# A change to a kernel

A Trainium2 kernel in raw Bass. Each change is traced through the code before it is run; then its result is given, and at the end why.

## The inputs

From the reference program:

~~~python
kernel_name = 'mk_prb_d1_jaxref_r4_9d34b8'
_drawn_inputs = setup_inputs
def setup_inputs(seed: int=0):
    np.random.seed(seed)
    _w = jnp.asarray
    def _L0_attn_setup():
        import jax, jax.numpy as jnp
        import numpy as np
        B, L, C, H, W = (4, 1024, 256, 16, 128)
        D = C // H
        STRIDE = W // 2
        def _local_attention(x, w_qkv, b_qkv, w_out, b_out):
            b, l, c = x.shape
            pad = -l % W
            x = jnp.pad(x, ((0, 0), (0, pad), (0, 0)))
            lp = l + pad
            qkv = (x @ w_qkv + b_qkv).reshape(b, lp, 3, H, D).transpose(2, 0, 3, 1, 4)
            q, k, v = (qkv[0], qkv[1], qkv[2])
            nw = (lp - W) // STRIDE + 1
            idx = jnp.arange(nw)[:, None] * STRIDE + jnp.arange(W)[None, :]
            qw = q[:, :, idx, :]
            kw = k[:, :, idx, :]
            vw = v[:, :, idx, :]
            scores = jnp.einsum('bhnqd,bhnkd->bhnqk', qw, kw) / jnp.sqrt(jnp.float32(D))
            probs = jax.nn.softmax(scores, axis=-1)
            ow = jnp.einsum('bhnqk,bhnkd->bhnqd', probs, vw)
            o = ow.transpose(0, 2, 3, 1, 4).reshape(b, nw * W, c)
            o = o @ w_out + b_out
            return o[:, :l, :]
        key = jax.random.key(seed)
        k0, k1, k2 = jax.random.split(key, 3)
        s = 0.02
        return {'x': jax.random.normal(k0, (B, L, C), jnp.float32), 'w_qkv': jax.random.normal(k1, (C, 3 * C), jnp.float32) * s, 'b_qkv': jnp.zeros((3 * C,), jnp.float32), 'w_out': jax.random.normal(k2, (C, C), jnp.float32) * s, 'b_out': jnp.zeros((C,), jnp.float32)}
    _L0_attn_in = _L0_attn_setup()
    def _L0_ffn_setup():
        import jax, jax.numpy as jnp
        import numpy as np
        TOP_K = 2
        key = jax.random.key(seed)
        k1, k2, k3, k4 = jax.random.split(key, 4)
        B, T, D, H, E = (2, 512, 256, 512, 8)
        x = jax.random.normal(k1, (B, T, D), dtype=jnp.float32)
        w12 = jax.random.normal(k2, (E, 2 * H, D), dtype=jnp.float32) * D ** (-0.5)
        w3 = jax.random.normal(k3, (E, D, H), dtype=jnp.float32) * H ** (-0.5)
        gate_w = jax.random.normal(k4, (E, D), dtype=jnp.float32) * D ** (-0.5)
        return {'x': x, 'w12': w12, 'w3': w3, 'gate_w': gate_w}
    _L0_ffn_in = _L0_ffn_setup()
    _d = {'L0_attn_x': _L0_attn_in['x'], 'L0_attn_w_qkv': _L0_attn_in['w_qkv'], 'L0_attn_b_qkv': _L0_attn_in['b_qkv'], 'L0_attn_w_out': _L0_attn_in['w_out'], 'L0_attn_b_out': _L0_attn_in['b_out'], 'L0_ffn_w12': _L0_ffn_in['w12'], 'L0_ffn_w3': _L0_ffn_in['w3'], 'L0_ffn_gate_w': _L0_ffn_in['gate_w']}
    _x0 = _d['L0_attn_x']
    _d['L0_attn_x'] = jax.random.normal(jax.random.fold_in(jax.random.key(seed), 1), (8, 512, 256), dtype=_x0.dtype)
    del _x0
    return _d
def setup_inputs(seed=0):
    import zlib
    import numpy as np
    out = dict(_drawn_inputs(seed))
    spreads = {'L0_attn_b_qkv': (0.0, 0.285), 'L0_attn_b_out': (0.0, 0.1)}
    factors = {'L0_attn_w_qkv': 7.014}
    for name, (base, spread) in spreads.items():
        noise = np.random.default_rng([zlib.crc32(name.encode()), seed]).standard_normal(out[name].shape)
        drawn = base * np.exp(spread * noise) if base else spread * noise
        out[name] = jnp.asarray(drawn.astype(out[name].dtype))
    for name, factor in factors.items():
        out[name] = (out[name] * factor).astype(out[name].dtype)
    return out
~~~

## The kernel

This version passes the check below. Parts that the changes do not touch are left out, as marked.

~~~python
from contextlib import ExitStack
import concourse.bass as bass
from concourse import mybir
F32 = mybir.dt.float32
BF16 = mybir.dt.bfloat16
F32R = mybir.dt.float32r
I32 = mybir.dt.int32
U32 = mybir.dt.uint32
ALU = mybir.AluOpType
ACT = mybir.ActivationFunctionType
AX_X = mybir.AxisListType.X
AX_XY = mybir.AxisListType.XY
P = 128
B, L, D = 8, 512, 256
NC_D = D // P
TB = L // P
NT = B * TB
H, HD = 16, 16
WIN, STRIDE = 128, 64
NWIN = L // WIN
SPAN = STRIDE * (NWIN - 1) + WIN
HH = H // 2
UNITS = 2 * NWIN
HQ = HH // 2
SCALE = float(HD) ** -0.5
E, FH = 8, 512
FC = FH // P
# ... lines 28 to 34 left out
EARLY = 4
FIRST_EXPERTS = 1
LATE = 6
LAST = B - 1
EXACT_UP = 4
DOWN_ORDER = (3, 0, 1, 2, 6, 7, 5, 4)
DOWN_AT = (0, 1, 4, 6, 8)
BY_DVE_ALONE = 2
EXTRA = 4
OWN = EXTRA + 1
LATER_AT = ((0, 1, 1, 2), (1, 1, 1, 2), (1, 1, 1, 2), (2, 2, 2, 0))
SCATTERS = (4,) + (5,) * 13 + (2,)
WU, WD = NC_D * 2 * FH, FC * D
WE = WU + WD
EPS = 1e-5
BANK = 512
FAR = -3.0e38
ROUND = 1.5 * 2.0 ** 23
GROUPS = ((0, 3), (3, 2), (5, 1))
NLEV = 6
STK = NLEV * HD
DEEP = STK + 2 * HH
BLOCKS = (0, 2, 1, 3)
CHUNKS = 4
NPART = 3
# ... lines 60 to 65 stand in the diff
    def add(self, k=1):
        self.n += k
        return self.n
    def now(self, less=0):
        return self.n - less
def wait_some(eng, sem, value):
    if not (isinstance(value, int) and value == 0):
        eng.wait_ge(sem, value)
def layer(nc, x, wqkv, bqk, bv, wout, bout, gate, wexp, out):
    with ExitStack() as ctx:
        def sb(name, shape, dt=F32):
            return ctx.enter_context(nc.sbuf_tensor(name, shape, dt))
        def shared(name, shape, dt):
            with nc.sbuf_tensor(name, shape, dt) as buffer:
                return buffer
        def sem(name):
            return ctx.enter_context(nc.semaphore(name))
        xs_dram = nc.dram_tensor("xs_scratch", (SLOT_TILES * P, ROW), F32, kind="Internal").ap()
        ys_dram = nc.dram_tensor("ys_scratch", (DUMP_ROW + PADS, D), F32, kind="Internal").ap()
        pd_dram = nc.dram_tensor("parts_scratch", (B, 2, 2, NLEV, P, SPAN), BF16, kind="Internal").ap()
        xt_dram = nc.dram_tensor("xt_scratch", (B, P, NC_D, SPAN), F32, kind="Internal").ap()
        rows_dram = nc.dram_tensor("rows_scratch", (EXTRA * L, D), F32, kind="Internal").ap()
# ... lines 88 to 96 left out
        stack = H * SPAN // 2
        DOWN_HIGH = shared_behind(stack, "DOWN_HIGH", [P, E, FC * D], F32R)
        QALL = sb("QS", [P, 2, H, SPAN], BF16)
        QS = QALL[0:STK]
        BETWEEN = sb("BETWEEN", [P, E * FC * D - 2 * stack])
        at = 3 * FC * D - stack
        XOUT = BETWEEN[:, at:at + 2 * TB * D].rearrange("p (b n d) -> p b n d", b=2, n=TB)
        DENS = BETWEEN[:, at + 2 * TB * D:at + (2 * TB + 1) * D]
        KS = sb("KS", [DEEP, 2, H, SPAN], BF16)[:, ::-1]
        HOT = sb("HOT", [DEEP, HH], BF16)[STK:DEEP]
        EJ = sb("EJ", [1, XS_TILES], I32)[:]
        XTS = shared("XTS", [P, 2, 2, NC_D, P], F32R)
        HTS = shared_behind(4 * D, "HTS", [P, 2, FC, P], F32R)
        WORK = sb("WORK", [P, 4928])
        VW = sb("VW", [P, NWIN, HH, 3 * HD])
        WQKV = sb("WQKV", [P, NC_D, 3 * D])
# ... lines 113 to 119 left out
        SMALL = sb("SMALL", [P, 4 + HH])
        BQK, MNEG = SMALL[:, 0:4], SMALL[:, 4:4 + HH]
        MH = sb("MH", [P, 2, 2 * HH], BF16)
# ... lines 123 to 125 left out
        nq = 4 * SPAN // 2
        PARTS = WORK[:, 0:NPART * nq].bitcast(BF16).rearrange("p (l k t) -> p l k t", l=NPART, k=4)
        at = NPART * nq
        REST = WORK[:, at:at + SPAN]
        at += SPAN
        XNT = WORK[:, at:at + NC_D * SPAN].rearrange("p (c t) -> p c t", c=NC_D)
        at += NC_D * SPAN
        PT = WORK[:, at:at + 4 * BANK].rearrange("p (r n) -> p r n", r=4)
        assert at + 4 * BANK <= 4928
        at = 0
        def work(n):
            nonlocal at
            at += n
            assert at <= 4928
            return WORK[:, at - n:at]
# ... lines 141 to 143 left out
        assert at <= NPART * nq + SPAN
        at = NPART * nq + 3 * SPAN + 2 * BANK
        HID = work(2 * FH).rearrange("p (b n) -> p b n", b=2)
        YS = (SIDE[:], OTS[:].rearrange("p c n -> p (c n)"))
        at = 0
        def temp(n, dt=F32):
            nonlocal at
            at += n
            assert at <= E * WE
            v = WALL[:, at - n:at]
            return v if dt == F32 else v.bitcast(dt)
        at = EARLY * WE
# ... lines 156 to 169 left out
        assert at <= LATE * WE
        at = LATE * WE
        OH1, OH2, RANK, SLOT, PICK = (temp(NT * E).rearrange("p (t e) -> p t e", e=E) for _ in range(5))
        TOT, INC, EXC, RMASK = (temp(NT * E) for _ in range(4))
# ... lines 174 to 190 left out
        spare = QALL[:, 1].rearrange("p h t -> p (h t)")[:, 0:2 * n].bitcast(F32)
# ... lines 192 to 195 left out
        def values_of(n):
            return VW[:, n].rearrange("p h (k d) -> p k h d", k=3)[:, 0:3:2]
        def values_in(bk):
            return bk.rearrange("p (k h d) -> p k h d", k=2, d=HD)
# ... lines 200 to 202 left out
        PS = ctx.enter_context(nc.psum_tensor("PS", [P, 8 * BANK], F32))
        def bank(k, n=1):
# ... lines 205 to 208 left out
        O_BANK, T_BANK, W_BANK, R_BANK = bank(4), bank(5), bank(6), bank(7)
        SHIFT_ROW = T_BANK[STK:DEEP, 0:P // 2].bitcast(BF16)
        TOK_BANK = (bank(5), bank(6))
        FIRST_BANK = (bank(2), bank(3), bank(0), bank(1))
        FIRST_VALUES = (bank(4), bank(7))
# ... lines 214 to 218 left out
        consts_in = sem("consts_in")
        consts_made = sem("consts_made")
        var_ready = sem("var_ready")
        std_ready = sem("std_ready")
        xn_ready = sem("xn_ready")
        tok_full, tok_free = sem("tok_full"), sem("tok_free")
        first_full = sem("first_full")
        values_taken = sem("values_taken")
        temps_done = sem("temps_done")
        xt_out = [None] + [sem(f"xt_out{b}") for b in range(1, B)]
        gates_full, gates_taken = sem("gates_full"), sem("gates_taken")
        xnt_in = sem("xnt_in")
        bv_ready = sem("bv_ready")
        hot_made = sem("hot_made")
        mask_ready = sem("mask_ready")
        ranks_full, ranks_taken = sem("ranks_full"), sem("ranks_taken")
        gap_ready = sem("gap_ready")
        e2_ready = sem("e2_ready")
        bases_ready = sem("bases_ready")
        early_done = sem("early_done")
        pads_ready, pads_out = sem("pads_ready"), sem("pads_out")
# ... lines 240 to 246 stand in the diff
        o_full, o_free = sem("o_full"), sem("o_free")
        sides_ready, recip_ready, turned_ready = sem("sides_ready"), sem("recip_ready"), sem("turned_ready")
        own_scaled, later_scaled = sem("own_scaled"), sem("later_scaled")
        own_ready, later_ready = sem("own_ready"), sem("later_ready")
        r_full, r_free = sem("r_full"), sem("r_free")
        part0_ready = sem("part0_ready")
        parts_ready = sem("parts_ready")
        parts_out = [sem(f"parts_out{blk}") for blk in range(4)]
        stack_in = [[sem(f"stack_in{par}_{half}") for half in range(2)] for par in range(2)]
        scored = sem("scored")
        weights_in = sem("weights_in")
        phase_done = sem("phase_done")
        y_stored = sem("y_stored")
        xs_in = [sem("xs_in0"), sem("xs_in1")]
        xt_full, xt_high, xt_free = sem("xt_full"), sem("xt_high"), sem("xt_free")
        rows_out = [sem(f"rows_out{b}") for b in range(EXTRA)]
        high_ready = [sem("high_ready0"), sem("high_ready1")]
        low_ready = [sem("low_ready0"), sem("low_ready1")]
        h1_full, silu_ready = sem("h1_full"), sem("silu_ready")
        h2_full, hid_done = sem("h2_full"), sem("hid_done")
        ht_full, ht_high, ht_free = sem("ht_full"), sem("ht_high"), sem("ht_free")
# ... lines 268 to 277 left out
        def counts():
            return {k: Count() for k in ("T", "W", "S", "ST", "O", "R", "PV", "NB", "QK")}
# ... lines 280 to 282 left out
        def weights_of(eng, j, half):
            at = eng.value_load(EJ[0:1, bass.ds(j, 1)], min_val=0, max_val=E - 1) * WE
            return WALL[:, bass.ds(at, 2 * NC_D * FH)].rearrange("p (c h n) -> p c h n", c=NC_D, h=2)[:, :, half, :]
# ... lines 286 to 294 left out
        def _(sp):
            xv = x.rearrange("(t p) d -> p t d", p=P)
            for g in range(4):
                sp.dma_start(XN[:, 8 * g:8 * g + 8, :], xv[:, 8 * g:8 * g + 8, :]).then_inc(x_in[g], 16)
            def store_xt(src):
                sp.wait_ge(tok_free, 2 * src + 2)
                sp.dma_start(xt_dram[src], XT[src][:, :, 0:SPAN]).then_inc(xt_out[src], 16)
            def outs(nb, half):
                for n in (2 * half, 2 * half + 1):
                    blk = BLOCKS[n]
                    sp.wait_ge(parts_ready, nb * 4 + n + 1)
                    to = pd_dram[nb, blk // 2, blk % 2].rearrange("l p t -> p l t")
                    if blk < 2:
                        for l, (row, rows) in enumerate(GROUPS):
                            sp.dma_start(to[:, row:row + rows, :],
                                         PARTS[:, l:l + 1, blk, :].to_broadcast([P, rows, SPAN])
                                         ).then_inc(parts_out[blk], 16)
                    else:
                        sp.dma_start(to[:, 0:NPART, :], PARTS[:, :, blk, :]).then_inc(parts_out[blk], 16)
            def backs(nb, par, half):
                for blk in BLOCKS[2 * half:2 * half + 2]:
                    of = pd_dram[nb, blk // 2, half].rearrange("l (d h) t -> (l d) (h t)", h=HH)
                    sp.wait_ge(parts_out[blk], PARTS_OUT[blk // 2] * (nb + 1))
                    stack = (QS, KS)[blk // 2][0:STK, par, half * HH:(half + 1) * HH]
                    if blk < 2:
                        sp.dma_start(stack, of).then_inc(stack_in[par][half], 16)
                    else:
                        for row, rows in GROUPS:
                            sp.dma_start(stack[HD * row:HD * (row + rows)], of[0:HD * rows]
                                         ).then_inc(stack_in[par][half], 16)
            outs(0, 0)
            outs(0, 1)
            backs(0, 0, 0)
            backs(0, 0, 1)
            store_xt(1)
            store_xt(2)
# ... lines 331 to 337 stand in the diff
            for src in range(4, B - 1):
                store_xt(src)
            store_xt(B - 1)
            for src in range(2, B):
                sp.wait_ge(xt_out[src], 16)
            rv = rows_dram.rearrange("(t p) d -> p t d", p=P)
            ov = out.rearrange("(t p) d -> p t d", p=P)
            def load_experts(first, last):
                for e in range(first, last):
                    n = WE // CHUNKS
                    for c in range(CHUNKS):
                        w = slice(e * WE + c * n, e * WE + (c + 1) * n)
                        sp.dma_start(WALL[:, w], wexp[:, w]).then_inc(weights_in if e < LATE else late_in, 16)
            yv = ys_dram[0:DUMP_ROW].rearrange("(k t p) d -> p t k d", k=2, p=P)
            def rest(b):
                t = slice(b * TB, (b + 1) * TB)
                sp.dma_start(XR[:, t, :], xv[:, t, :]).then_inc(rest_in[b], 16)
                for k in range(2):
                    sp.dma_start(YG[:, t, k, :], yv[:, t, k, :]).then_inc(rest_in[b], 16)
            def rows_back(b):
                t = slice(b * TB, (b + 1) * TB)
                sp.wait_ge(rows_out[b], 16)
                sp.dma_start(XN[:, t, :], rv[:, t, :]).then_inc(rows_in[b], 16)
                rest(b)
            def begin(b):
                if b:
                    sp.wait_ge(probs_ready, 2 * UNITS * b + 2)
# ... lines 365 to 367 left out
            def send(b):
                sp.wait_ge(r_free, b * NWIN + (NWIN + 1))
                t = slice(b * TB, (b + 1) * TB)
                sp.dma_start(ov[:, t, :], XN[:, t, :]).then_inc(out_done, 16)
            def keep(b):
                sp.wait_ge(r_free, (b + 1) * NWIN + 1)
                sp.dma_start(rv[:, b * TB:(b + 1) * TB, :], XOUT[:, b % 2]).then_inc(rows_out[b], 16)
            begin(0)
            load_experts(FIRST_EXPERTS, EARLY - 1)
            sp.wait_ge(early_done, 1)
            load_tokens(1)
            load_experts(EARLY - 1, LATE)
            for b in range(1, EXTRA):
# ... lines 381 to 383 left out
                if b == 2:
                    sp.wait_ge(temps_done, 1)
                    sp.wait_ge(pads_out, 16 * PAD_TILES)
                    load_experts(LATE, E)
            keep(EXTRA - 1)
            sp.wait_ge(firsts_out, 16 * NT)
            sp.wait_ge(seconds_out, 16 * NT)
            sp.wait_ge(pads_out, 16 * PAD_TILES)
            xsv = xs_dram.rearrange("(j p) d -> j p d", p=P)
            for j in range(XS_TILES):
                if j > 1:
                    sp.wait_ge(xt_full, j - 1)
                    sp.wait_ge(ids_taken, j - 1)
                sp.dma_start(XS[:, j % 2, :], xsv[min(j, SLOT_TILES - 1)]).then_inc(xs_in[j % 2], 16)
            sp.wait_ge(y_stored, 1)
            rows_back(0)
            sp.dma_start(KS[STK:DEEP, 1], KS[STK:DEEP, 0]).then_inc(hot_back, 16)
            def send_later(src):
                sp.wait_ge(later_ready, (src + 1) * TB)
                t = slice(src * TB, (src + 1) * TB)
                sp.dma_start(ov[:, t, :], XR[:, t, :]).then_inc(out_done, 16)
# ... lines 405 to 420 left out
            for n in range(NWIN):
                sp.wait_ge(r_free, LAST * NWIN + n + 2)
                t = LAST * TB + n
                sp.dma_start(ov[:, t, :], XN[:, t, :]).then_inc(out_done, 16)
            sp.wait_ge(out_done, 16 * (B - 1 + NWIN))
        @block.gpsimd
        def _(pool):
# ... lines 428 to 441 left out
            for part in range(2):
                one(pool.affine_select(out=HOT, in_=HOT, compare_op=ALU.not_equal, fill=1.0, base=-HH * part,
                                       pattern=[[-1, HH]], channel_multiplier=1))
# ... lines 445 to 473 left out
            def combine(t, first, ready):
# ... lines 475 to 477 left out
                pool.tensor_tensor(out=total, in0=total, in1=YG[:, t, 1, :], op=ALU.add).then_inc(ready, 1)
# ... lines 479 to 482 left out
            def later(i):
# ... lines 484 to 488 left out
                else:
                    pool.wait_ge(r_free, src * NWIN + n + 2)
                combine(i, XN[:, i, :], later_ready)
            def find_slots():
# ... lines 493 to 495 left out
                for k, one_hot in enumerate((OH1, OH2)):
# ... lines 497 to 503 left out
            def send(at, rows, done):
                pool.indirect_dma_start(xs_dram, bass.IndirectOffsetOnAxis(SLOTS[:, at:at + 1], 0),
                                        rows, None).then_inc(done, 16)
            def send_rows(n):
                for i in range(sent.now(), sent.add(n)):
                    if i < NT:
                        send(i, XROWS[:, i, :], firsts_out)
                    elif i < NT + PAD_TILES:
# ... lines 512 to 525 left out
            for w, n in enumerate(SCATTERS):
# ... lines 527 to 529 left out
            divide(EXTRA * NWIN - 1)
# ... lines 531 to 547 left out
            for b in range(EXTRA, B):
                for n in range(NWIN):
# ... lines 550 to 553 left out
                    if b * NWIN + n < B * NWIN - 1:
                        divide(b * NWIN + n)
            pool.wait_ge(sides_ready, 2 * B * NWIN)
            pool.wait_ge(r_full, B * NWIN - 1)
            for k in range(NC_D):
                pool.wait_ge(recip_ready, B * NWIN + k)
# ... lines 560 to 562 left out
        def _(act):
            c = counts()
            act.dma_start(WQKV[:], wqkv).then_inc(consts_in, 16)
# ... lines 566 to 572 left out
            act.sem_inc(o_free, 1)
            act.sem_inc(ht_free, 1)
            def take_sqrt(g):
                act.wait_ge(var_ready, g + 1)
                act.activation(STD[:, 8 * g:8 * g + 8], VAR[:, 8 * g:8 * g + 8], ACT.Sqrt).then_inc(std_ready, 1)
            def take_part(blk, bk, full, n):
                wait_some(act, parts_out[blk], PARTS_OUT[blk // 2] * ((c["NB"].add() - 1) // 4))
                act.wait_ge(full, n)
                act.activation(PARTS[:, 0, blk, :], bk[:, 0:SPAN], ACT.Identity,
                               bias=BQK[:, blk:blk + 1]).then_inc(part0_ready, 1)
            def load_expert(e):
                n = WE // CHUNKS
                for c in range(CHUNKS):
                    w = slice(e * WE + c * n, e * WE + (c + 1) * n)
                    act.dma_start(WALL[:, w], wexp[:, w]).then_inc(weights_in, 16)
            def hot_rows(par, half):
                act.activation(KS[STK:DEEP, par, half * HH:(half + 1) * HH, :],
                               HOT.unsqueeze(2).to_broadcast([2 * HH, HH, SPAN]), ACT.Copy).then_inc(hot_made, 1)
            act.wait_ge(consts_made, HOT_MADE)
            hot_rows(0, 0)
            take_sqrt(0)
            hot_rows(0, 1)
# ... lines 595 to 603 stand in the diff
            for i in range(NT // 2):
                if i % 3 == 0 and i // 3 < FIRST_EXPERTS:
                    act.wait_ge(x_in[3], 16)
                    load_expert(i // 3)
                b = 2 * i // TB
                act.wait_ge(tok_full, i + 1)
                act.activation(XT[b][:, :, i % 2 * 2 * P:(i % 2 + 1) * 2 * P],
                               TOK_BANK[i % 2].rearrange("p (c n) -> p c n", c=NC_D), ACT.Copy).then_inc(tok_free, 1)
                if i == 1:
# ... lines 613 to 620 stand in the diff
                if i % 2 == 0 and i >= 4:
                    take_gates(i // 2 - 2)
            take_gates(B - 2)
            take_gates(B - 1)
            def take_shift(par, u):
                n, half = u // 2, u % 2
                to = QALL[STK:DEEP, par, half * HH:(half + 1) * HH, n * STRIDE:n * STRIDE + WIN]
                act.wait_ge(t_full, c["T"].add())
                act.activation(to, SHIFT_ROW.unsqueeze(1).to_broadcast([2 * HH, HH, WIN]), ACT.Copy
                               ).then_inc(t_free, 1)
            def exps(u, q):
                act.wait_ge(st_full, c["ST"].add())
                act.activation(PT[:, 2 * (u % 2) + q, :], ST_BANK[q], ACT.Exp, scale=SCALE).then_inc(probs_ready, 1)
            def sides():
                n = c["O"].add()
                act.wait_ge(o_full, n)
                wait_some(act, turned_ready, n - 1)
                act.activation(SIDE[:], O_SUMS, ACT.Copy).then_inc(sides_ready, 1)
                act.activation(DENS, O_COUNTS, ACT.Copy).then_inc(sides_ready, 1)
                act.wait_ge(sides_ready, 2 * n)
                act.sem_inc(o_free, 1)
            def scale(t, src, ready):
                act.wait_ge(rest_in[src], 48)
                for k in range(2):
                    act.activation(YG[:, t, k, :], YG[:, t, k, :], ACT.Copy, scale=PW[:, k, t:t + 1]).then_inc(ready, 1)
            def batch(b):
                last = b == LAST
                for u in range(UNITS):
                    if not (last and u == UNITS - 1) and not (b == EXTRA and u == 0):
# ... lines 650 to 657 stand in the diff
                    if b >= OWN and u % 2 == 1:
                        scale(b * TB + u // 2, b, own_scaled)
                    if b == 0 and u == 1:
                        act.wait_ge(gap_ready, 2)
                        act.activation(E2, PA, ACT.Exp).then_inc(e2_ready, 1)
                    if u % 2 == 1:
                        if b == EXTRA and u == 1:
# ... lines 665 to 671 stand in the diff
            def bring_table(of):
                act.activation(PROBE, BQK[:, 0:1], of)
            bring_table(ACT.Exp)
            take_shift(0, 0)
            act.wait_ge(xt_out[1], 16)
            act.wait_ge(xt_out[2], 16)
            exps(0, 0)
            exps(0, 1)
            for stage in range(2):
                if stage == 0:
                    for b in range(EXTRA):
                        batch(b)
                    take_shift(EXTRA % 2, 1)
                else:
                    for b in range(EXTRA, B):
                        batch(b)
                    break
                def high_part(j, k, half, used=None):
                    weights = weights_of(act, j, half)
                    if used is not None:
                        act.wait_ge((h1_full, h2_full)[half], used)
                    act.activation(WS[:, 1 - k, half, 0], weights, ACT.Copy
# ... lines 694 to 697 left out
                act.wait_ge(probs_ready, c["ST"].now() + 2)
# ... lines 699 to 701 left out
                def take_ht(j):
                    act.wait_ge(ht_full, j + 1)
                    act.activation(HTS[:, 0], bank(6).rearrange("p (c n) -> p c n", c=FC), ACT.Copy
                                   ).then_inc(ht_high, 1)
                def take_exact_xt(j, k):
                    act.wait_ge(xt_full, j + 1)
                    act.activation(EXACT_XTS[:, k], bank(4 + k)[:, 0:D].rearrange("p (c n) -> p c n", c=NC_D),
                                   ACT.Copy).then_inc(xt_free, 1)
                def take_xt(j, k):
                    act.wait_ge(xt_full, j + 1)
                    act.activation(XTS[:, k, 0], bank(4 + k)[:, 0:D].rearrange("p (c n) -> p c n", c=NC_D),
                                   ACT.Copy).then_inc(xt_high, 1)
                def take_y(j, k, stored):
                    act.wait_ge(y_full, j + 1)
                    wait_some(act, y_out[k], 16 * stored)
                    act.activation(YS[k], bank(7)[:, 0:D], ACT.Copy).then_inc(ys_ready, 1)
                def high_down(n):
# ... lines 719 to 723 left out
                    if e == 5:
                        act.wait_ge(turned_ready, EXTRA * NWIN)
                    act.activation(DOWN_HIGH[:, e], WALL[:, e * WE + WU:(e + 1) * WE], ACT.Copy
# ... lines 727 to 771 left out
        def _(dve):
# ... lines 773 to 785 left out
            for s in (r_free, w_free, ys_ready):
# ... lines 787 to 790 left out
            def variance(g):
                lo, hi = 8 * g, 8 * g + 8
                dve.wait_ge(x_in[g], 16)
                for t in range(lo, hi):
                    dve.bn_stats(out=STAT[:, t, :], in_=XN[:, t, :]).then_inc(dve_step, 1)
                    step.add()
                dve.wait_ge(dve_step, step.now())
                me, mo = STAT[:, lo:hi, 1], STAT[:, lo:hi, 4]
                ve, vo = STAT[:, lo:hi, 2], STAT[:, lo:hi, 5]
                mean, var, dif, tmp = MEAN[:, lo:hi], VAR[:, lo:hi], DIF[:, lo:hi], TMP[:, lo:hi]
# ... lines 801 to 811 left out
            def normalise(g):
                lo, hi = 8 * g, 8 * g + 8
                rs, var, tmp = RS[:, lo:hi], VAR[:, lo:hi], TMP[:, lo:hi]
                dve.wait_ge(std_ready, g + 1)
                link(dve.reciprocal(out=rs, in_=STD[:, lo:hi]))
# ... lines 817 to 820 left out
                for t in range(lo, hi):
# ... lines 822 to 825 left out
            def split(n, first=False):
                blk = BLOCKS[n]
                wait_some(dve, parts_ready, c["QK"].now())
                dve.wait_ge(part0_ready, c["QK"].add())
                dve.wait_ge(*((first_full, n + 1) if first else (w_full, c["W"].add())))
                bk = FIRST_BANK[blk] if first else W_BANK
                rest = dve.scalar_tensor_tensor(out=REST, in0=bk[:, 0:SPAN], scalar=BQK[:, blk:blk + 1],
# ... lines 833 to 835 left out
                else:
                    rest.then_inc(w_free, 1)
                    dve.wait_ge(w_free, c["W"].now() + 1)
# ... lines 839 to 886 left out
            def pads():
                rows = INC.rearrange("p (e t) -> p e t", e=E)[:, :, NT - 1]
                before = EXC.rearrange("p (e t) -> p e t", e=E)[:, :, 0]
                link(tt(SIZE, rows, before, ALU.subtract))
# ... lines 891 to 910 left out
            def take_max():
                k = c["S"].now() % 2
                wait_some(dve, mh_ready, c["S"].now())
                dve.wait_ge(s_full, c["S"].add())
                red(MNEG, S_BANKS.rearrange("p (h k) -> p h k", k=WIN), ALU.max, negate=True).then_inc(s_free, 1)
                dve.wait_ge(s_free, c["S"].now())
                link(dve.tensor_copy(MH[:, k, 0:HH], MNEG))
                tt(MH[:, k, HH:2 * HH], MNEG, MH[:, k, 0:HH], ALU.subtract).then_inc(mh_ready, 1)
# ... lines 919 to 956 left out
            def batch(b, first=None):
                last = b == LAST
                pending = b and not ends(b - 1)
                for u in range(UNITS):
                    if not last and u < 4:
                        split(u)
                    if not (last and u >= UNITS - 3):
                        take_max()
                    if u in (2, 4, 6) or (u == 0 and pending):
                        invert()
                    if first == 0:
                        if u == 0:
                            route(1)
                        if u == 2:
                            take_ranks()
                            bases()
                            pads()
                        if u == 3:
                            experts_of_tiles()
                            shares()
                    if u == 1 and pending:
                        project(b - 1, NWIN - 1)
                    if last and u == UNITS - 1:
                        invert_last()
# ... lines 981 to 987 stand in the diff
                        for n in range(*DOWN_AT[0:2]):
                            low_down(n)
                    project(b, NWIN - 1)
            for stage in range(2):
                if stage == 0:
                    for b in range(EXTRA):
                        batch(b, first=b)
                else:
                    for b in range(EXTRA, B):
                        batch(b)
                    break
                dve.wait_ge(r_free, c["R"].now() + 1)
                def hidden(j, k):
                    dve.wait_ge(silu_ready, j + 3)
                    dve.wait_ge(h2_full, j + 1)
                    tt(HID[:, k, :], HID[:, k, :], bank(2 * k + 1), ALU.mult).then_inc(hid_done, 1)
                def low_xt(j, k):
                    dve.wait_ge(xt_high, j + 1 - EXACT_UP)
                    tt(XTS[:, k, 1], bank(4 + k)[:, 0:D].rearrange("p (c n) -> p c n", c=NC_D),
                       XTS[:, k, 0].bitcast(F32), ALU.subtract).then_inc(xt_free, 1)
                def low_ht(j):
# ... lines 1009 to 1026 left out
                    if j + 2 >= EXACT_UP:
                        low_xt(j + 2, k)
                        low_part(dve, j + 2, k, 1)
                with dve.Fori(EXACT_UP // 2, SLOT_TILES // 2) as i:
                    for k in range(2):
                        j = 2 * i + k
                        low_ht(j)
                        low_part(dve, j + 2, k, 0)
                        hidden(j + 1, 1 - k)
                        low_xt(j + 2, k)
                        low_part(dve, j + 2, k, 1)
                low_ht(SLOT_TILES - 1)
                dve.wait_ge(low_ready[1], XS_TILES - EXACT_UP)
                dve.sem_inc(phase_done, 1)
                dve.wait_ge(phase_done, 3)
        @block.tensor
        def _(pe):
            c = counts()
            def mm(o, a, b, start=True, stop=True):
                return pe.matmul(o, a, b, start=start, stop=stop)
            def project_block(o, blk, xt, full):
                for ch in range(NC_D):
# ... lines 1049 to 1056 stand in the diff
            def turn_pair(i):
                pe.wait_ge(xn_ready, 2 * i + 2)
                if i > 1:
                    pe.wait_ge(tok_free, i - 1)
                for ch in range(NC_D):
                    for k in range(2):
                        last = pe.transpose(TOK_BANK[i % 2][:, (2 * ch + k) * P:(2 * ch + k + 1) * P],
                                            XN[:, 2 * i + k, ch * P:(ch + 1) * P], IDF[:])
                last.then_inc(tok_full, 1)
# ... lines 1066 to 1072 stand in the diff
                                  XT[b][:, ch, j * P:(j + 1) * P], ch == 0, ch == NC_D - 1)
                last.then_inc(gates_full, 1)
            def turn_gates(b):
                pe.wait_ge(gates_taken, b + 1)
                to = G_BANK.rearrange("p (b j e) -> p b j e", b=B, j=TB)[:, b]
                mm(to, GTS[:, b % 2, :], IDF[:].rearrange("p (j e) -> p j e", j=TB)[:, :, 0:E]).then_inc(scored, 1)
            for i in range(NT // 2):
                turn_pair(i)
                if i == 1:
                    pe.wait_ge(gate_in, 16)
                    pe.wait_ge(consts_in, 80)
# ... lines 1084 to 1090 stand in the diff
                if i % 2 == 1 and i >= 3:
                    gates(i // 2 - 1)
            turn_gates(B - 2)
            gates(B - 1)
            pe.wait_ge(bv_ready, NC_D)
            for ch in range(NC_D):
                last = mm(BV_BANK, BVB[:, ch, :], WOUT[:, ch, :], ch == 0, ch == NC_D - 1)
            turn_gates(B - 1)
            def queries_keys(blk):
                pe.wait_ge(w_free, c["W"].now() + 1)
# ... lines 1101 to 1108 stand in the diff
                mm(bank(7)[:, 0:NT * E], BEFORE, MASK.rearrange("p t e -> p (t e)"))
                mm(bank(7)[:, NT * E:2 * NT * E], ONES, MASK.rearrange("p t e -> p (t e)")).then_inc(ranks_full, 1)
            def scores(par, u):
                n, half = u // 2, u % 2
                wait_some(pe, s_free, c["S"].now())
                w = slice(n * STRIDE, n * STRIDE + WIN)
                for h in range(HH):
                    last = mm(S_BANKS[:, h * WIN:(h + 1) * WIN], QS[:, par, half * HH + h, w],
                              KS[0:STK, par, half * HH + h, w])
                last.then_inc(s_full, 1)
                c["S"].add()
            def shift_row():
                g = c["T"].now()
                pe.wait_ge(mh_ready, g + 1)
                wait_some(pe, t_free, g)
                pe.transpose(SHIFT_ROW, MH[:, g % 2, :], IDB).then_inc(t_full, 1)
                c["T"].add()
            def shifted(par, u):
                n, half = u // 2, u % 2
                w = slice(n * STRIDE, n * STRIDE + WIN)
                pe.wait_ge(t_free, c["ST"].now() // 2 + 1)
                for q in range(2):
                    pe.wait_ge(probs_ready, c["ST"].now() + 1)
# ... lines 1132 to 1138 stand in the diff
                n, half = u // 2, u % 2
                if half == 0:
                    pe.wait_ge(o_free, c["O"].now() + 1)
                pe.wait_ge(probs_ready, 2 * c["PV"].now() + 4)
                c["PV"].add()
                cols = slice(half * HD, half * HD + 2 * HD)
                for kind in range(2):
                    for h in range(HH):
                        group, chunk = h % HQ, h // HQ
                        at = kind * D + chunk * P
                        last = mm(O_BANK[group * GROUP:(group + 1) * GROUP, at:at + P],
                                  UNIT[:, cols] if kind else VW[:, n, h, cols],
                                  PT[:, 2 * (u % 2) + chunk, group * WIN:(group + 1) * WIN],
                                  half == 0 and kind == 0 and chunk == 0, half == 1 and kind == 1 and chunk == 1)
                if half:
                    last.then_inc(o_full, 1)
                    c["O"].add()
            def project():
                pe.wait_ge(turned_ready, c["R"].now() + 1)
                pe.wait_ge(r_free, c["R"].now() + 1)
                for ch in range(NC_D):
                    if c["R"].now() == B * NWIN - 1 and ch:
                        pe.wait_ge(turned_ready, B * NWIN + ch)
                    last = mm(R_BANK[:, 0:D], OTS[:, ch, :], WOUT[:, ch, :], ch == 0, ch == NC_D - 1)
                last.then_inc(r_full, 1)
                c["R"].add()
            for half in range(2):
                pe.wait_ge(stack_in[0][half], STACK_IN)
            pe.wait_ge(consts_made, CONSTS)
            pe.wait_ge(hot_made, 4)
            scores(0, 0)
            scores(0, 1)
            shift_row()
            scores(0, 2)
            shift_row()
            shifted(0, 0)
            def batch(b, first=None):
                par, last, ends = b % 2, b == LAST, b in (EXTRA - 1, LAST)
                for u in range(UNITS):
                    if not last:
                        if u == 0:
# ... lines 1180 to 1186 stand in the diff
                    elif not last:
                        k = u + 3 - UNITS
                        if k < 2:
                            pe.wait_ge(stack_in[1 - par][k], STACK_IN * ((b + 1) // 2 + 1))
                        scores(1 - par, k)
                    weighted(u)
                    if u < UNITS - 1:
                        shifted(par, u + 1)
                    elif not last:
                        if b == EXTRA:
                            pe.wait_ge(hot_back, 16)
                        shifted(1 - par, 0)
                    if not (last and u >= UNITS - 2):
                        shift_row()
                    if first == 0 and u == 1:
                        ranks()
                    if first == 0 and u == 3:
                        pe.wait_ge(ranks_taken, 1)
                    if u % 2 == 1 and (u > 1 or (b and b != EXTRA)):
                        project()
                if ends:
                    project()
            for stage in range(2):
# ... lines 1210 to 1216 left out
                pe.wait_ge(r_full, c["R"].now())
                pe.wait_ge(o_free, c["O"].now() + 1)
                pe.wait_ge(t_free, c["T"].now())
                pe.wait_ge(w_free, c["W"].now() + 1)
                pe.wait_ge(s_free, c["S"].now())
                pe.wait_ge(probs_ready, c["ST"].now() + 2)
# ... lines 1223 to 1225 left out
                def tokens(j, k):
                    pe.wait_ge(xs_in[k], (j - k) * 8 + 16)
                    pe.wait_ge(xt_free, j + 1)
                    for ch in range(NC_D):
                        last = pe.transpose(bank(4 + k)[:, ch * P:(ch + 1) * P], XS[:, k, ch * P:(ch + 1) * P], IDF[:])
                    last.then_inc(xt_full, 1)
                def up(j, k, half):
                    full, free = ((h1_full, silu_ready), (h2_full, hid_done))[half]
# ... lines 1234 to 1238 left out
                    for ch in range(NC_D):
                        for lx, lw in ((0, 0), (0, 1), (1, 0)):
                            last = mm(bank(2 * k + half), XTS[:, k, lx, ch, :],
                                      WS[:, 1 - k, half, lw, ch, :], n == 0, n == 3 * NC_D - 1)
                            n += 1
                    last.then_inc(full, 1)
# ... lines 1245 to 1250 left out
                def exact_up(j, k, half, e):
                    full, free = ((h1_full, silu_ready), (h2_full, hid_done))[half]
# ... lines 1253 to 1255 left out
                    for ch in range(NC_D):
                        last = mm(bank(2 * k + half), EXACT_XTS[:, k, ch],
                                  WALL[:, bass.ds(e * WE + (2 * ch + half) * FH, FH)], ch == 0, ch == NC_D - 1)
                    last.then_inc(full, 1)
                high_parts = DOWN_HIGH[:].rearrange("p e n -> p (e n)")
                def down(j, e):
# ... lines 1262 to 1264 left out
                    for f in range(FC):
                        high = high_parts[:, bass.ds(e * WD + f * D, D)]
                        for part, of in ((0, high), (1, high), (0, DOWN_LOW[:, bass.ds(e * WE + f * D, D)])):
                            last = mm(bank(7)[:, 0:D], HTS[:, part, f, :], of, n == 0, n == 3 * FC - 1)
# ... lines 1269 to 1277 left out
                pe.wait_ge(r_free, c["R"].now() + 1)
# ... lines 1279 to 1312 left out
def kernel(**inputs):
# ... lines 1314 to 1319 left out
    def by_lane(w):
        return np.swapaxes(w.reshape(*w.shape[:-1], 4, HH, HD), -1, -2).reshape(w.shape)
# ... lines 1322 to 1342 left out
~~~

## The check

Each version is built for the chip and then run in the instruction-level simulator with its race detector on. The run must end, and the outputs must be finite and agree with the reference within bounds. A version can fail by a data race, a semaphore race, a deadlock, NaN or inf, wrong values, a read of memory that it has not written, or a refusal by the build. The simulator fills memory that was never written with NaN and refuses most reads of bytes that still belong to an earlier tile.

## Change 1, to the kernel above

~~~diff
--- before.py
+++ after.py
@@ -60,6 +60,9 @@
 STACK_IN = (1 + len(GROUPS)) * 16
 PARTS_OUT = (len(GROUPS) * 16, 16)
 GROUP = 32
+VBLOCKS = -(-SPAN // P)
+BLOCK_USES = 4 + VBLOCKS
+VTAKES = (((0, 0, P), (1, STRIDE, P)), ((2, 0, P), (1, 0, STRIDE)), ((3, STRIDE, P),), ((3, 0, STRIDE),))
 class Count:
     def __init__(self, start=0):
         self.n = start
@@ -240,7 +243,7 @@
         firsts_out, seconds_out = sem("firsts_out"), sem("seconds_out")
         ids_made, ids_taken = sem("ids_made"), sem("ids_taken")
         t_full, t_free = sem("t_full"), sem("t_free")
-        w_full, w_free = sem("w_full"), sem("w_free")
+        w_full, w_free, block_taken = sem("w_full"), sem("w_free"), sem("block_taken")
         s_full, s_free = sem("s_full"), sem("s_free")
         mh_ready = sem("mh_ready")
         st_full, probs_ready = sem("st_full"), sem("probs_ready")
@@ -331,7 +334,7 @@
             store_xt(3)
             def load_tokens(b, first=False):
                 if not first:
-                    sp.wait_ge(w_full, b * 8)
+                    sp.wait_ge(w_full, b * BLOCK_USES)
                 sp.dma_start(XNT, xt_dram[b + 1]).then_inc(xnt_in, 16)
             sp.wait_ge(xt_out[1], 16)
             load_tokens(0, True)
@@ -595,9 +598,11 @@
             take_sqrt(1)
             hot_rows(1, 0)
             hot_rows(1, 1)
-            def take_values(n, bk, full, ready):
+            def take_values(i, bk, full, ready):
                 act.wait_ge(full[0], full[1])
-                act.activation(values_of(n), values_in(bk), ACT.Copy).then_inc(ready, 1)
+                for n, lo, hi in VTAKES[i]:
+                    last = act.activation(values_of(n)[lo:hi], values_in(bk)[lo:hi], ACT.Copy)
+                last.then_inc(ready, 1)
             def take_gates(b):
                 act.wait_ge(gates_full, b + 1)
                 act.activation(GTS[:, b % 2, :], GT_BANK[:, b % 2, :], ACT.Copy).then_inc(gates_taken, 1)
@@ -613,8 +618,8 @@
                     act.wait_ge(consts_in, 80)
                     for n, blk in enumerate(BLOCKS):
                         take_part(blk, FIRST_BANK[blk], first_full, n + 1)
-                    for n in range(NWIN):
-                        take_values(n, FIRST_VALUES[n // 2][:, n % 2 * D:(n % 2 + 1) * D], (first_full, 6 + n // 2 * 2),
+                    for take, n in enumerate((0, 1, 1, 2)):
+                        take_values(take, FIRST_VALUES[n // 2][:, n % 2 * D:(n % 2 + 1) * D], (first_full, 6 + n // 2),
                                     values_taken)
                 if i in (3, 10):
                     take_sqrt(2 + i // 10)
@@ -650,8 +655,10 @@
                         take_shift((b + (u + 1) // UNITS) % 2, (u + 1) % UNITS)
                     if not last and u < 4:
                         take_part(BLOCKS[u], W_BANK, w_full, c["W"].add())
-                    elif not last and u < UNITS - 1:
-                        take_values(u - 4, W_BANK[:, 0:D], (w_full, c["W"].add()), w_free)
+                    elif not last and u == 4:
+                        take_values(0, W_BANK[:, 0:D], (w_full, c["W"].add()), w_free)
+                    elif not last and u == UNITS - 2:
+                        take_values(1, W_BANK[:, 0:D], (w_full, c["W"].add()), block_taken)
                     if b >= EXTRA and u % 2 == 0:
                         for i in range(*later_tiles(b, u // 2)):
                             scale(i, i // TB, later_scaled)
@@ -665,7 +672,8 @@
                             act.wait_ge(y_stored, 1)
                         sides()
                     if u == UNITS - 1 and not last:
-                        take_values(NWIN - 1, W_BANK[:, 0:D], (w_full, c["W"].add()), w_free)
+                        take_values(2, W_BANK[:, 0:D], (w_full, c["W"].now()), w_free)
+                        take_values(3, W_BANK[:, D:2 * D], (w_full, c["W"].add()), w_free)
                     if not (last and u == UNITS - 1):
                         exps((u + 1) % UNITS, 0)
                         exps((u + 1) % UNITS, 1)
@@ -981,7 +989,7 @@
                     if u % 2 == 1 and u > 1:
                         project(b, u // 2 - 1)
                 if not last:
-                    c["W"].add(NWIN)
+                    c["W"].add(VBLOCKS)
                 if ends(b):
                     if not last:
                         invert()
@@ -1049,8 +1057,9 @@
                     last = mm(o, WQKV[:, ch, blk * P:(blk + 1) * P], xt[:, ch, 0:SPAN], ch == 0, ch == NC_D - 1)
                 last.then_inc(full, 1)
             def project_values(o, n, xt, full):
+                rows = min(P, SPAN - n * P)
                 for ch in range(NC_D):
-                    last = mm(o, xt[:, ch, n * STRIDE:n * STRIDE + WIN], WQKV[:, ch, 2 * D:3 * D],
+                    last = mm(o[0:rows], xt[:, ch, n * P:n * P + rows], WQKV[:, ch, 2 * D:3 * D],
                               ch == 0, ch == NC_D - 1)
                 last.then_inc(full, 1)
             pe.wait_ge(consts_made, IDENTITY_MADE)
@@ -1066,7 +1075,7 @@
             def gates(b):
                 pe.wait_ge(tok_free, 2 * b + 2)
                 if b == 0:
-                    pe.wait_ge(values_taken, NWIN)
+                    pe.wait_ge(values_taken, len(VTAKES))
                 for ch in range(NC_D):
                     for j in range(TB):
                         last = mm(GT_BANK[j * GROUP:(j + 1) * GROUP, b % 2, :], GW[:, ch, :],
@@ -1084,7 +1093,7 @@
                     pe.wait_ge(tok_free, 2)
                     for blk in BLOCKS:
                         project_block(FIRST_BANK[blk][:, 0:SPAN], blk, XT[0], first_full)
-                    for n in range(NWIN):
+                    for n in range(VBLOCKS):
                         project_values(FIRST_VALUES[n // 2][:, n % 2 * D:(n % 2 + 1) * D], n, XT[0], first_full)
                 if i % 2 == 1 and i >= 5:
                     turn_gates(i // 2 - 2)
@@ -1101,8 +1110,9 @@
                 project_block(W_BANK[:, 0:SPAN], blk, XNT, w_full)
                 c["W"].add()
             def values(n):
-                pe.wait_ge(w_free, c["W"].now() + 1)
-                project_values(W_BANK[:, 0:D], n, XNT, w_full)
+                last = n == VBLOCKS - 1
+                pe.wait_ge(w_free, c["W"].now() + (0 if last else 1))
+                project_values(W_BANK[:, D:2 * D] if last else W_BANK[:, 0:D], n, XNT, w_full)
                 c["W"].add()
             def ranks():
                 pe.wait_ge(mask_ready, 2)
@@ -1132,7 +1142,14 @@
                     for hq in range(HQ):
                         h = q * HQ + hq
                         o = ST_BANK[q][:, hq * WIN:(hq + 1) * WIN]
-                        last = mm(o, KS[:, par, half * HH + h, w], QALL[0:DEEP, par, half * HH + h, w])
+                        moving = QALL[0:DEEP, par, half * HH + h, w]
+                        if n % 2 == 0:
+                            last = mm(o, KS[:, par, half * HH + h, w], moving)
+                        else:
+                            for part in range(2):
+                                at = (n + 1 - part) * STRIDE
+                                last = mm(o[part * STRIDE:(part + 1) * STRIDE],
+                                          KS[:, par, half * HH + h, at:at + STRIDE], moving)
                     last.then_inc(st_full, 1)
                     c["ST"].add()
             def weighted(u):
@@ -1180,7 +1197,7 @@
                             pe.wait_ge(xnt_in, b * 16 + 16)
                         if u < 4:
                             queries_keys(BLOCKS[u])
-                        else:
+                        elif u < BLOCK_USES:
                             values(u - 4)
                     if u < UNITS - 3:
                         scores(par, u + 3)
~~~

### Trace

1. Hunks in order.
- Constants `VBLOCKS`, `BLOCK_USES`, `VTAKES`: NWIN = 4 and SPAN = 320, so VBLOCKS = 3 and BLOCK_USES = 7.
- New semaphore `block_taken`.
- `load_tokens` waits `w_full` at b * 7 instead of b * 8.
- `take_values` copies one or two partition ranges of a PSUM block into VW.
- First-batch takes use blocks (0, 1, 1, 2) and first_full 6 + n // 2.
- ACT `batch`: take 0 at u = 4, take 1 at u = 6 into `block_taken`, takes 2 and 3 at u = 7.
- DVE adds 3 to its W count.
- PE `project_values` produces 128-token blocks; the `gates` wait uses `len(VTAKES)`; the first batch makes three blocks.
- PE `values`: the last block goes to `W_BANK[:, D:2 * D]` with a wait that is one lower.
- `shifted`: odd windows use two half matmuls.
- PE `batch` calls `values` at u = 4, 5, 6 only.

2. Does the value layout match the score layout? Block 0 holds tokens 0-127, block 1 holds 128-255, and block 2 holds 256-319 on 64 partitions. Take 0 fills VW[0] and VW[1][64:128] with tokens 64-127. Take 1 fills VW[2] and VW[1][0:64] with tokens 128-191. Take 2 fills VW[3][64:128] with 192-255, and take 3 fills VW[3][0:64] with 256-319. In `shifted`, n = 1 gives `at` = 128 for partitions 0-63 and 64 for partitions 64-127; n = 3 gives 256 and 192. The key orders agree. `weighted` sums over all keys, so the rotation is harmless.

3. Are the half matmuls legal? Each has 64 output partitions, starting at 0 or 64, with K = DEEP = 112 rows from partition 0 and 128 columns. Both are column tiles of one row tile, and the Trainium skill (PSUM page) lets different column tiles use one bank at once. Each has start and stop set and nothing accumulates, so a first_mm clear loses nothing. Matmuls complete in program order, so `last.then_inc(st_full, 1)` covers both.

4. First batch. `first_full` ends at 4 + 3 = 7. Blocks 0 and 1 share bank 4, and their takes wait for 6, which is after both writes; block 2 in bank 7 waits for 7. The read of bank 4 never overlaps a write of it. `values_taken` rises by 4 and `gates` waits for len(VTAKES) = 4. The take of block 2 reads partitions 0-63 only, exactly the `o[0:rows]` written. That part is sound.

5. Counts on `w_free`. The visible PE waits need one initial increment, from DVE's `for s in (r_free, w_free, ys_ready)` loop, whose body is left out. Batch 0: four splits bring it to 5; `values(0)` waits 5; take 0 makes 6; `values(1)` waits 6. `values(2)` has W = 6 and waits 6 + 0 = 6. Takes 2 and 3 make 8, and batch 1's first block waits 7 + 1 = 8. A batch adds 7 in all. DVE's count is 4 + 3 = 7, so its first split of batch 1 waits `w_full` 8 and then `w_free` 9, which is 8 plus its own increment. No deadlock here. `load_tokens(1)` waits `w_full` 7, after the third block has read XNT.

6. Are VW rows overwritten while `weighted` reads them? Take 0 at u = 4 waits w_full 5, and that block comes after weighted(3) on PE, so VW[0] and VW[1] are finished. Take 1 waits w_full 6, which precedes weighted(5) on PE; however, ACT's `take_shift` at u = 6 first waits for the eighth `t_full`, from the shift_row at the end of PE's u = 5. That follows weighted(5), closing VW[2]. Takes 2 and 3 follow `sides()`, which waits o_full of weighted(7). VW[3] is safe.

7. Bank 6 during the last block. Take 1 reads `W_BANK[:, 0:D]`; `values(2)` writes `W_BANK[:, D:2 * D]`. Both are in bank 6 and share quadrants 0 and 1 (partitions 0-63). What keeps them apart? Take 1 increments `block_taken`, which is new, so unchanged omitted lines cannot wait on it, and no changed line does. The wait `c["W"].now() + (0 if last else 1)` is 6 in batch 0, already met by take 0 before `values(1)` was issued.

8. Could other PE waits order it? Between values(1) and values(2), PE runs scores(1-par, 0), weighted(5), shifted(par, 6), shift_row and project. weighted(5) waits probs_ready 2 * 5 + 4 = 14, given by the exps at ACT's u = 4. shifted waits t_free 7, from ACT's take_shift at u = 5, and probs_ready for earlier exps. shift_row waits mh_ready 8 from DVE and t_free 7. project waits turned_ready 2, which rests on sides of u = 3, and r_free. None of these reaches ACT's u = 6.

9. And the other direction? Take 1 waits t_full 8 and w_full 6, not w_full 7. So after shift_row PE issues project and then values(2), while ACT does take_shift(7) and then take 1. The two are released by the same PE instruction and run side by side. The Trainium skill's PSUM page says a TensorE write and a ScalarE read of one bank × quadrant collide even at disjoint columns. The separate column half does not help. This recurs in batches 0 to 6.

10. Take 2 reads block 1 again at u = 7 after only a w_full wait of 6. By then `sides()` has waited for weighted(7), which PE issued after values(2), and matmuls complete in order. That read is ordered. Take 3 waits w_full 7. Only take 1 is exposed.

11. Weighing. Indices, counts, VW reuse and the rotated key order hold. What remains is an unordered pair on bank 6: the PE write of block 2 against ACT's take 1, with `block_taken` incremented and never waited on. Values would probably come out right in the simulator since columns differ, so the forecast is a report of a PSUM bank conflict in the first batch. The doubt is whether the detector sees this pair on the simulated schedule.

Verdict before the run: it fails with a data race (chance of passing: 12 in 100).

### Result

The version failed with a data race.

~~~text
PsumBankConflict: PSUM bank conflict (core 0): Activation READ(PS) and the earlier PE WRITE(PS) both use PSUM bank 6, partitions 0-31, and nothing orders them: the earlier instruction is PE instruction #428 and engine Activation is only synchronized with PE instructions through #424.
Prior Instruction I-4953 :  PE Matmult out=[dt.float32@PS_set+3328:[[4096, 64], [1, 256]]] in=[dt.float32@WQKV_set+1280:[[1536, 128], [1, 256]], dt.float32@WORK_set+2816:[[4928, 128], [1, 64]]] start_tensor_calc=False stop_tensor_calc=True tile_size=(128, 64) tile_position=(0, 0)  update:S[w_full]++1
Current Instruction I-2019 : ACT Activation wait:S[w_full]>=6 out=[dt.float32@VW_set+768:[[1536, 128], [32, 2], [48, 8], [1, 16]]] in=[dt.float32@PS_set+3072:[[4096, 128], [1, 256]], 0, 1, 0] func=ActivationFunctionType.Copy 
~~~

## Trying a fix

Steps 7 to 9 found this fault. PE #428 is the third block, written by `values(2)` at PS+3328, which is `W_BANK[:, D:2 * D]`. The Activation READ at PS+3072 is take 1. Activation knows PE only through #424, the `w_full` 6 block. PE must wait for `block_taken`, once per batch, before that write.

~~~diff
--- before.py
+++ after.py
@@ -1112,4 +1112,6 @@
             def values(n):
                 last = n == VBLOCKS - 1
+                if last:
+                    pe.wait_ge(block_taken, c["W"].now() // BLOCK_USES + 1)
                 pe.wait_ge(w_free, c["W"].now() + (0 if last else 1))
                 project_values(W_BANK[:, D:2 * D] if last else W_BANK[:, 0:D], n, XNT, w_full)
~~~

At the third block PE's W is 7b + 6, so the wait is b + 1, the number of takes 1 done through batch b. Take 1 needs the `t_full` from PE's u = 5 and nothing from PE's u = 6, so no cycle forms. Takes 2 and 3 already follow weighted(7) through `sides()`. The remaining risk is a left-out use of bank 6's upper columns or a second hidden fault. Chance of passing: 87 in 100.

The patched version passed the check.

The run confirms that waiting for take 1 before the third block removes the bank 6 report, with no deadlock or later fault; the patched version was not run on a chip. The patch cures the fault. It gives up the overlap of `values(2)` with take 1 and keeps the three-block layout. One sentence written before this run was wrong: #424 is not the `w_full` 6 block. The eight matmuls of `scores` alone lie between that block and `values(2)`, so it is more than four instructions before #428. With two matmuls each in `project` and `values(2)`, and waits not numbered, #424 is the transpose of `shift_row`, whose `t_full` 8 ACT's `take_shift` at u = 6 waits for, as step 9 says. Letting take 1 increment `w_free` and take 2 `block_taken`, with the full `+ 1` wait in `values`, would by the counts also order the pair, untested.

## Why change 1 failed

By the Trainium skill's PSUM page, a TensorE write and a ScalarE read of one bank × quadrant need an order even at disjoint columns. Before the change, `values` always waited `c["W"].now() + 1` on `w_free`, so each block waited for the take of the block before it. A chip could be harmed too, where the two accesses overlap in time: the page reports `PSUM_COLLISION` and mostly wrong data for colliding readers.

The trace in hindsight. The verdict was right. Step 7 decided it, with steps 8 and 9 closing both directions; the recount of their waits agrees. The patched version adds just the wait that step 7 found missing, and it passed, which bears out steps 5, 6 and 10 as far as this check tests them.

Step 5 took the initial `w_free` increment from a loop whose body is left out; the printed waits need it. Step 11's "would probably come out right" is a guess that the runs do not test. Its doubt whether the detector sees the pair is settled by the message.

To carry over. When a PSUM write to other columns of the same bank × quadrant is allowed to start before the previous block has been read, look in both directions for a wait that orders writer and reader per bank × quadrant; an order in either direction is enough. Moving to other columns of the same bank × quadrant does not separate two engines, and a new semaphore that is only incremented orders nothing.
